# A change to a kernel

A Trainium2 kernel in raw Bass. Each change is traced through the code before it is run; then its result is given, and at the end why.

## The inputs

The reference program's inputs, by name, type and shape:

~~~text
L0_attn_x: float32 [4, 1024, 128]
L0_attn_Wq: float32 [128, 128]
L0_attn_Wk: float32 [128, 128]
L0_attn_Wv: float32 [128, 128]
L0_attn_Wo: float32 [128, 128]
L0_attn_W_down_kv: float32 [128, 32]
L0_attn_W_up_k: float32 [32, 128]
L0_attn_W_up_v: float32 [32, 128]
L0_ffn_w_router: float32 [128, 8]
L0_ffn_fc1_w: float32 [8, 128, 256]
L0_ffn_fc2_w: float32 [8, 128, 128]
L0_ffn_gate_w: float32 [128, 256]
L0_ffn_up_w: float32 [128, 256]
L0_ffn_down_w: float32 [256, 128]
~~~

## The kernel

This version passes the check below. Parts that the changes do not touch are left out, as marked.

~~~python
from contextlib import ExitStack
import numpy as np
import concourse.bass as bass
from concourse import mybir
F32 = mybir.dt.float32
F32R = mybir.dt.float32r
BF16 = mybir.dt.bfloat16
I32 = mybir.dt.int32
U32 = mybir.dt.uint32
ALU = mybir.AluOpType
ACT = mybir.ActivationFunctionType
AX_X = mybir.AxisListType.X
P = 128
HEADS = 16
HD = 8
CLAMP = 10000.0
DECAY_RATE = 0.01 * 0.01
# ... lines 18 to 20 left out
NPART = 2
GROUPS = [(0, 4, 0, 40), (4, 7, 40, 72)]
GROUP = GROUPS[-1][1]
BLOCKS = GROUPS[-1][3]
def shape_constants(S, D):
    pos = np.arange(S, dtype=np.float64) - S // 2
    rows = np.stack([np.exp(-DECAY_RATE * pos), np.exp(DECAY_RATE * pos)]).astype(np.float32)
    j, i = np.arange(P)[:, None].astype(np.float64), np.arange(P)[None, :].astype(np.float64)
    diag = np.exp(-2 * DECAY_RATE * np.maximum(j - i, 0.0))
# ... lines 30 to 38 stand in the diff
def block_kernel(nc, x, Wq, Wk, Wv, Wo, Wd, Wuk, Wuv, Wr, fc1, fc2, gate_w, up_w, down_w,
                 decay_rows, const_pack, decay_band, out):
    B, S, D = x.shape
    L = Wd.shape[1]
    E, _, F2 = fc1.shape
    F = F2 // 2
    NT = S // P
    HALF = S // 2
    CT = HALF // P
    NCH = B * 2
    QUADS = HEADS // 4
# ... lines 50 to 53 left out
    UB = 4
    UNITS = BLOCKS // UB
    HROWS = NPART * NPART * HD
# ... lines 57 to 63 left out
    stack_dram = nc.dram_tensor("stack_dram", (2, NCH, HEADS * HROWS, 2 * HALF), F32, kind="Internal").ap()
    sorted_dram = nc.dram_tensor("sorted_dram", (BLOCKS * P, D), F32, kind="Internal").ap()
    result_dram = nc.dram_tensor("result_dram", (BLOCKS * P, D), F32, kind="Internal").ap()
    expert_dram = nc.dram_tensor("expert_dram", (E, P, 3 * F), F32, kind="Internal").ap()
    raw_dram = nc.dram_tensor("raw_dram", (2, P, S), F32, kind="Internal").ap()
    with ExitStack() as ctx:
        def sb(name, shape, dt=F32):
            return ctx.enter_context(nc.sbuf_tensor(name, shape, dt))
        def sem(name):
            return ctx.enter_context(nc.semaphore(name))
        x_tok = sb("x_tok", [P, 2, HALF])
        xT = sb("xT", [P, 2, HALF])
        qk = sb("qk", [P, 2, 2, HALF])
        V = sb("V", [P, 2, NT, HEADS // 2, 3 * (HD + 1)])
        keys = sb("keys", [P, 2, 2, 2, HALF], F32R)
        queries = sb("queries", [P, 2, 2, HALF], F32R)
        stage = sb("stage", [P, 2, 2, NPART, 2, HALF], F32R)
        pool_f = sb("pool_f", [P, 2, HALF])
        rows_sb = sb("rows_sb", [P, 2, S])
        cpk = sb("cpk", [P, const_pack.shape[1]])
# ... lines 84 to 86 left out
        osb = sb("osb", [P, 2, HALF])
        rec = sb("rec", [P, 2, 32])
        Wq_sb = sb("Wq_sb", [P, D])
        Wkv_sb = sb("Wkv_sb", [P, 3, D])
# ... lines 91 to 96 stand in the diff
        a_tok = sb("a_tok", [P, 2, HALF])
        aT = sb("aT", [P, HALF])
        y_pre = sb("y_pre", [P, HALF])
# ... lines 100 to 117 left out
        before = cpk[:, 2 * P + 64:3 * P + 64]
        all_ones = cpk[:, 3 * P + 64:4 * P + 64]
        ones = all_ones[:, 0:1]
        at = [4 * P + 64]
# ... lines 122 to 128 stand in the diff
        kflat = keys[:, :, :, :, :].rearrange("p u h v s -> p (u h v s)").bitcast(F32)
        AHEAD = 4
        wblk = [w.rearrange("p (k n) -> p k n", k=UB) for w in (
# ... lines 132 to 137 stand in the diff
        acc = [buf[:, n, :] for buf in (x_tok, xT) for n in range(2)] + [qk[:, n, m, :] for n in range(2) for m in range(2)]
        y_blk = pflat[:, 2 * HALF:4 * HALF].rearrange("p (u s) -> p u s", u=2)
        silu = pflat[:, 4 * HALF:7 * HALF].rearrange("p (u s) -> p u s", u=3)
# ... lines 141 to 148 left out
        g_scores, g_probs, g_pT, g_V = (pflat[:, n * S:(n + 1) * S] for n in range(4))
        g_stat = test[:, 4:8]
        g_part, g_acc, g_out = y_blk[:, 0, :], y_blk[:, 1, :], xT_blk[:, 0, :]
# ... lines 152 to 157 stand in the diff
        rows_sent = [sem("rows_sent0"), sem("rows_sent1")]
        x_loaded = [sem("x_loaded0"), sem("x_loaded1")]
        res_loaded = [sem("res_loaded0"), sem("res_loaded1")]
        wkv_added, fold_done, fold_copied = sem("wkv_added"), sem("fold_done"), sem("fold_copied")
# ... lines 162 to 171 stand in the diff
        side_ready, side_kept = sem("side_ready"), sem("side_kept")
        chosen_ready, slots_ready = sem("chosen_ready"), sem("slots_ready")
        ring_ready, ring_by_dve, ring_by_act = sem("ring_ready"), sem("ring_by_dve"), sem("ring_by_act")
        unit_rows_loaded = [sem(f"unit_rows_loaded{n}") for n in range(AHEAD)]
        blocks_loaded = [sem(f"blocks_loaded{n}") for n in range(AHEAD)]
        results_stored = [sem("results_stored0"), sem("results_stored1")]
        results_gathered = [sem("results_gathered0"), sem("results_gathered1")]
        combined = sem("combined")
        var_ready, xn_ready = sem("var_ready"), sem("xn_ready")
        gap_ready, gexp_ready = sem("gap_ready"), sem("gexp_ready")
        var2_ready, rstd2_ready, out_ready = sem("var2_ready"), sem("rstd2_ready"), sem("out_ready")
        stored = sem("stored")
        test_ready = sem("test_ready")
        fast_over = sem("fast_over")
        g_x_in, g_band_in, g_raw_out, g_loaded, g_res_in, g_stored = (sem(n) for n in (
            "g_x_in", "g_band_in", "g_raw_out", "g_loaded", "g_res_in", "g_stored"))
        g_pe, g_dve, g_act, g_chain = sem("g_pe"), sem("g_dve"), sem("g_act"), sem("g_chain")
        gp_pe, gp_dve, g_pairs = sem("gp_pe"), sem("gp_dve"), sem("g_pairs_begun")
# ... lines 190 to 197 left out
        def side_places(c):
            d, p = c - 1, c + 2
            if c == NCH - 1:
                places = {("o", 2 * d + 1): (1,), ("a", d): (4,), ("wo", d): (7, 8), ("x", d): (14,), ("lg", d): (16, 17),
                          ("o", 2 * c): (18, 19), ("cnt", d): (22,)}
            elif c % 2:
                places = {("xT", p): (0,), ("o", 2 * d + 1): (1,), ("q", p): (4, 5, 6), ("a", d): (7, 8), ("k", p): (9,),
                          ("wo", d): (13, 14), ("v", p): (15, 16), ("o", 2 * c): (19, 20), ("x", d): (22,),
                          ("lg", d): (23, 24), ("norm", p): (26, 27), ("cnt", d): (29,)}
            else:
                places = {("o", 2 * d + 1): (1, 2), ("xT", p): (3, 4), ("q", p): (5,), ("a", d): (7, 8), ("k", p): (10, 11),
# ... lines 209 to 215 stand in the diff
                    or n[0] in ("a", "wo", "x", "lg", "cnt") and d < 0 or n[0] == "cnt" and d >= GROUP or n[0] == "o" and n[1] < 0]
            for n in gone:
                del places[n]
# ... lines 219 to 221 left out
        numbers = {}
# ... lines 223 to 237 left out
        LAST_STEPS = {0: "o", 1: "a", 2: "wo", 7: "x", 9: "lg"}
# ... lines 239 to 241 left out
        ring = {}
# ... lines 243 to 284 left out
        mv2 = [small_tile(CT * 2, 1) for _ in range(NCH)]
        var2, rstd2, shift2, w1, w2 = ([small_tile(CT) for _ in range(NCH)] for _ in range(5))
# ... lines 287 to 292 stand in the diff
            a = i // NPART if n == 0 else i % NPART
            return stage[:, p % 2, n, a, :, :].rearrange("r v s -> r (v s)").bitcast(F32)
        def tok(t):
            return slice(t * P, (t + 1) * P)
        def by_tile(v):
            return v.rearrange("p (t d) -> p t d", t=CT)
        PARTS = NPART * NPART * 16
        @block.sync
        def _(sp):
            def load_x(p):
                sp.dma_start(by_tile(x_tok[:, p % 2, :]), x_half[p]).then_inc(x_loaded[p % 2], 16)
            def load_res(d):
                if d >= 2:
                    sp.wait_ge(side_kept, numbers["wo", d - 2])
                sp.dma_start(by_tile(x_res[:, d % 2, :]), x_half[d]).then_inc(res_loaded[d % 2], 16)
# ... lines 308 to 347 stand in the diff
            def load_rows(u):
                if u >= AHEAD:
                    sp.wait_ge(ring_ready, ring["T", "unit", u - AHEAD][0])
                if u == FIRST_UNITS:
                    sp.wait_ge(rows_sent[1], 2 * (GROUP - GROUPS[0][1]) * CT * 16)
                sp.dma_start(x_blk[u % AHEAD].rearrange("p (k d) -> p k d", k=UB),
                             sorted_dram[u * HALF:(u + 1) * HALF, :].rearrange("(k p) d -> p k d", p=P)).then_inc(unit_rows_loaded[u % AHEAD], 16)
            def load_weights(u):
                if u >= AHEAD:
                    sp.wait_ge(ring_ready, ring["dn", "unit", u - AHEAD][0])
                for k in range(UB):
                    sp.dma_start(wblk[u % AHEAD][:, k, :], expert_dram[bass.ds(block_reg[u * UB + k], 1), :, :].rearrange("o p n -> (o p) n")).then_inc(blocks_loaded[u % AHEAD], 16)
            block_reg = []
            for Q in range(NQ):
                c, g = Q // QUADS, Q % QUADS
# ... lines 363 to 380 stand in the diff
                if c == NCH - 1:
                    sp.wait_ge(slots_ready, 2)
# ... lines 383 to 396 stand in the diff
            load_weights(0)
            sp.wait_ge(scores_ready, 2 * TILES)
# ... lines 399 to 405 left out
            for u in range(UNITS):
# ... lines 407 to 412 left out
                sp.dma_start(result_dram[u * HALF:(u + 1) * HALF, :].rearrange("(k p) d -> p k d", p=P),
                             y_blk[:, u % 2, :].rearrange("p (k d) -> p k d", k=UB)).then_inc(results_stored[u % 2], 16)
# ... lines 415 to 446 left out
        def _(pool):
            links = [0]
            def link(ins):
                links[0] += 1
                ins.then_inc(pool_chain, 1)
                pool.wait_ge(pool_chain, links[0])
            def rest(ins):
                links[0] += 1
                ins.then_inc(pool_chain, 1)
            def split(n, p, v):
                h = p % 2
                src, tab = qk[:, h, n, :], rows_sb[:, v ^ n, h * HALF:(h + 1) * HALF]
                hi, lo = (stage[:, h, n, a, v, :] for a in range(NPART))
                rest(nc.gpsimd.tensor_tensor(hi, src, tab, ALU.mult))
                link(nc.gpsimd.tensor_tensor(pool_f[:, v, :], src, tab, ALU.mult))
                rest(nc.gpsimd.tensor_tensor(lo, pool_f[:, v, :], hi.bitcast(F32), ALU.subtract))
            def split_end():
                pool.wait_ge(pool_chain, links[0])
                pool.sem_inc(split_by_pool, 1)
            def square(n, p):
                src = qk[:, p % 2, n, :]
# ... lines 468 to 473 left out
            def ln1_rows(d):
                pool.wait_ge(var_ready, d + 1)
                link(nc.gpsimd.tensor_tensor(rstd, var, mhalf, ALU.pow))
                rows = by_tile(xn[:, d, :])
# ... lines 478 to 487 left out
            def send(k, begun, n):
                for s in range(2):
                    if n + 2 * s:
                        pool.wait_ge(begun, n + 2 * s)
                    pool.indirect_dma_start(out=sorted_dram, out_offset=bass.IndirectOffsetOnAxis(ap=slots[:, s, k:k + 1], axis=0),
                                            in_=xn[:, k // CT, tok(k % CT)], in_offset=None,
                                            bounds_check=BLOCKS * P - 1, oob_is_err=False).then_inc(rows_sent[int(k >= GROUPS[0][1] * CT)], 16)
            def fetch(c):
                rows = [b1 * P for c0, c1, b0, b1 in GROUPS if c0 <= c < c1][0]
                if c >= 2:
                    pool.wait_ge(combined, c - 1)
                for s in range(2):
                    for t in range(CT):
                        pool.wait_ge(ring_ready, fetch_after(c, s * CT + t))
                        pool.indirect_dma_start(out=gathered[:, c % 2, s, tok(t)], out_offset=None, in_=result_dram[0:rows, :],
                                                in_offset=bass.IndirectOffsetOnAxis(ap=slots[:, s, c * CT + t:c * CT + t + 1], axis=0),
# ... lines 504 to 519 stand in the diff
                d, p = c - 1, c + 2
                if c == NCH - 2:
                    for k in range(2, 10):
                        send(k, exp_done, 2 * (TPC * c + 2 * k - 3))
                if p < NCH:
                    pool.wait_ge(side_kept, numbers["q", p])
# ... lines 526 to 534 stand in the diff
                    pool.wait_ge(side_kept, numbers["k", p])
                    squares_of(p)
# ... lines 537 to 549 left out
                if c == NCH - 3:
                    pool.wait_ge(rows_cleared, 16)
# ... lines 552 to 570 left out
            pool.wait_ge(side_kept, numbers["flag", 0])
# ... lines 572 to 582 left out
        def _(act):
            act.dma_start(Wkv_sb[:, 0, :], Wk).then_inc(s_wkv, 16)
            act.dma_start(Wkv_sb[:, 1, :], Wv).then_inc(s_wkv, 16)
# ... lines 586 to 608 stand in the diff
                    act.wait_ge(pv_done, m - 2)
                if crossing(m // TPC, m % NT):
# ... lines 611 to 646 left out
            act.wait_ge(side_kept, numbers["flag", 0])
            fits = act.value_load(flag[0:1, 0:1], min_val=0, max_val=P)
            with act.If(fits < P):
                act.wait_ge(fast_over, 1)
                for b in range(B):
                    with act.Fori(0, HEADS * NT) as n:
                        act.wait_ge(g_chain, n * 9 + (b * HEADS * NT * 9 + 7))
# ... lines 654 to 660 left out
        def _(pe):
            mm = nc.tensor.matmul
            def turn(dst, src, tiles=range(CT)):
# ... lines 664 to 670 stand in the diff
            turn(bank[0], x_tok[:, 0, :]).then_inc(first_turned, 1)
            pe.wait_ge(fold_copied, 1)
            mm(bank[3][0:L, 0:P], Wd_sb[:, :], wfold[:, 0, :], start=True, stop=True).then_inc(fold_done, 1)
            pe.wait_ge(x_loaded[1], 16)
            turn(bank[1], x_tok[:, 1, :]).then_inc(first_turned, 1)
# ... lines 676 to 700 stand in the diff
                for v, lo, hi in ((1, 0, cut), (0, cut, HALF)):
                    if lo == hi:
                        continue
                    for i in range(2):
                        rows = slice((2 * j + i) * HROWS, (2 * j + i + 1) * HROWS)
                        last = mm(bank[2 * s + i][:, lo:hi], keys[rows, u, kt // CT, v, tok(kt % CT)], queries[rows, u, v, lo:hi],
                                  start=True, stop=True)
                last.then_inc(scores_ready, 1)
            def outputs(m):
# ... lines 710 to 716 stand in the diff
                for i in range(4):
                    last = mm(bank[OUT_BANK][32 * i:32 * i + 2 * (HD + 1), :],
                              V[:, c // 2 % 2, kt, k + i, half * (HD + 1):(half + 2) * (HD + 1)], probs[:, m % 3, i, :],
# ... lines 720 to 722 left out
            def side(name):
                count[0] += 1
                assert numbers[name] == count[0], name
                if count[0] > 1:
                    pe.wait_ge(side_kept, count[0] - 1)
# ... lines 728 to 736 left out
            def beside(c, t):
                for name, at_tiles in side_places(c).items():
                    if t not in at_tiles:
                        continue
                    what, k = name
                    part, n = at_tiles.index(t), len(at_tiles)
                    tiles, cols = range(CT * part // n, CT * (part + 1) // n), slice(HALF * part // n, HALF * (part + 1) // n)
                    dst = bank[SIDE_BANK] if part else side(name)
                    if what == "xT":
                        pe.wait_ge(x_loaded[k % 2], 16 * (k // 2 + 1))
                        last = turn(dst, x_tok[:, k % 2, :], tiles)
# ... lines 748 to 753 stand in the diff
                        last = mm(dst[:, cols], wfold[:, 2, :], xT[:, k % 2, cols], start=True, stop=True)
                    elif what == "v":
# ... lines 756 to 759 left out
                    elif what == "wo":
                        pe.wait_ge(s_wo, 32)
# ... lines 762 to 771 left out
                    elif what == "cnt":
                        pe.wait_ge(chosen_ready, k + 1)
                        mm(dst[:, 0:E], before, running[:, CT, :], start=True, stop=True)
                        last = mm(dst[:, E:2 * E], all_ones, running[:, CT, :], start=True, stop=True)
                    else:
                        pe.wait_ge(test_ready, 1)
# ... lines 778 to 785 stand in the diff
                if m + 1 < TILES:
                    scores(2 * m + 2)
# ... lines 788 to 794 left out
            def place(name):
# ... lines 796 to 798 left out
                if ring_count[0] <= BANKS:
                    if n == OUT_BANK:
                        pe.wait_ge(o_evacuated, NQ // 2)
                    elif n == SIDE_BANK:
                        pe.wait_ge(side_kept, SIDE_TOTAL)
# ... lines 804 to 840 left out
            def last_step(k):
                what = LAST_STEPS[k]
# ... lines 843 to 931 left out
        def _(dve):
            tt, ts, stt = nc.vector.tensor_tensor, nc.vector.tensor_scalar, nc.vector.scalar_tensor_tensor
            copy, reduce = nc.vector.tensor_copy, nc.vector.tensor_reduce
            links = [0]
            def rest(ins):
                links[0] += 1
                ins.then_inc(dve_chain, 1)
# ... lines 939 to 954 stand in the diff
                              src.rearrange("r (t w k d) -> r w t k d", t=CT, w=2, k=HEADS // 2)[:, half]))
                return nc.vector.bn_stats(vstat[:, p, :], src)
            dve.wait_ge(s_wkv, 80)
            tt(Wkv_sb[:, 2, :], Wkv_sb[:, 0, :], Wkv_sb[:, 1, :], ALU.add).then_inc(wkv_added, 1)
            rest(nc.vector.memset(V[:, :, :, :, HD:HD + 1], 1.0))
            rest(nc.vector.memset(V[:, :, :, :, 3 * HD + 2:3 * HD + 3], 1.0))
            nc.vector.memset(V[:, :, :, :, HD + 1:2 * (HD + 1)], 0.0).then_inc(first_v_kept, 1)
            nc.vector.memset(y_pre[:, :], 0.0).then_inc(consts_done, 1)
            rest(nc.vector.memset(running[:, 0, :], 0.0))
            link(nc.vector.memset(bank[OUT_BANK], 0.0))
            link(nc.vector.memset(test[:, 0:4], 1.0))
# ... lines 966 to 978 stand in the diff
                assert numbers[name] == count[0], name
                dve.wait_ge(side_ready, count[0])
                return bank[SIDE_BANK]
            def keep(name, dst):
                copy(dst, taken(name)).then_inc(side_kept, 1)
# ... lines 984 to 1068 left out
            def order_rows(c0, c1, b0):
                n, off = c1 - c0, chunk_off_all[:, c0:c1, :]
                places = counts[:, c0:c1, 0:CT, :]
# ... lines 1072 to 1102 left out
            def fix_diagonal(n):
# ... lines 1104 to 1109 left out
                tt(d, d, diag_fix.unsqueeze(1).to_broadcast([P, 2, P]), ALU.mult).then_inc(diag_done, 1)
            def evacuate(R):
                dve.wait_ge(pv_done, 2 * NT * (R + 1))
                copy(osb[:, R % 2, :], bank[OUT_BANK]).then_inc(o_evacuated, 1)
            def take(c, t):
                places = side_places(c) if t else side_places(c - 1) if c else {}
                for name, at_tiles in places.items():
                    if at_tiles[-1] != (t - 1 if t else TPC - 1):
                        continue
                    what, k = name
                    if what == "xT":
# ... lines 1121 to 1131 stand in the diff
                    elif what == "k":
                        keep(name, qk[:, k % 2, 1, :])
                    elif what == "wo":
                        if k == 0:
                            dve.wait_ge(rows_cleared, 16)
                        add_residual(taken(name), k).then_inc(side_kept, 1)
                        dve.wait_ge(side_kept, numbers[name])
                        for i in range(CT):
                            rest(nc.vector.bn_stats(stats[:, i, :], y_pre[:, tok(i)]))
                    elif what == "v":
                        keep_values(k, taken(name)).then_inc(side_kept, 1)
# ... lines 1143 to 1146 left out
                    elif what == "lg":
                        keep_logits(taken(name)).then_inc(side_kept, 1)
                        dve.wait_ge(side_kept, numbers[name])
# ... lines 1150 to 1174 left out
                for c0, c1, b0, b1 in GROUPS:
                    step = m - (TPC * c1 + side_places(c1)["cnt", c1 - 1][-1] + 1)
                    if step == 0:
                        dve.wait_ge(side_kept, numbers["cnt", c1 - 1])
# ... lines 1179 to 1182 left out
                        order_rows(c0, c1, b0)
                    if step == 4:
# ... lines 1185 to 1200 stand in the diff
                dve_count[0] += 1
                assert (eng, k) == ("dve", dve_count[0]), name
                dve.wait_ge(ring_ready, number)
                return ring_bank(name)
            def hidden(w):
# ... lines 1206 to 1210 left out
                tt(hid[:, i % 4, :], silu[:, i % 3, :], b, ALU.mult).then_inc(ring_by_dve, 1)
            def add_down(w):
                b = from_ring(("dn",) + w)
                c = w[1]
                if w[0] == "shared":
                    if c >= GROUP:
                        dve.wait_ge(ring_by_dve, ring["dn", "dense", c, E - 1][2])
                    tt(acc[c], b, xn[:, c, :] if c < GROUP else acc[c], ALU.add).then_inc(ring_by_dve, 1)
# ... lines 1219 to 1226 left out
            def last_step(k):
                what = LAST_STEPS[k]
# ... lines 1229 to 1369 left out
~~~

## The check

Each version is built for the chip and then run in the instruction-level simulator with its race detector on. The run must end, and the outputs must be finite and agree with the reference within bounds. A version can fail by a data race, a semaphore race, a deadlock, NaN or inf, wrong values, a read of memory that it has not written, or a refusal by the build. The simulator fills memory that was never written with NaN and refuses most reads of bytes that still belong to an earlier tile.

## Change 1, to the kernel above

~~~diff
--- before.py
+++ after.py
@@ -30,9 +30,11 @@
     head_sum = np.zeros((P, 32))
     head_sum[np.arange(D), np.arange(D) // HD] = 1.0
     lane = np.tile(np.arange(8, dtype=np.float64), (P, 4))
+    product = np.arange(P) // HD % (NPART * NPART)
+    sign = -np.stack([product // NPART, product % NPART], axis=1)
     rows_of = [np.tril(np.ones((8, 8)), -1), np.tril(np.ones((GROUP, GROUP)), -1), P * np.arange(GROUP * 4), np.arange(BLOCKS)]
     pack = np.concatenate([np.eye(P), diag, head_sum, lane, np.triu(np.ones((P, P)), 1), np.ones((P, P))]
-                          + [np.tile(r.reshape(1, -1), (P, 1)) for r in rows_of], axis=1).astype(np.float32)
+                          + [np.tile(r.reshape(1, -1), (P, 1)) for r in rows_of] + [sign], axis=1).astype(np.float32)
     c = np.arange(2 * S - P, dtype=np.float64)[None, :]
     band = np.exp(-DECAY_RATE * np.abs(c - j - (S - P))).astype(np.float32)
     return rows, pack, band
@@ -91,6 +93,7 @@
         Wd_sb = sb("Wd_sb", [P, L])
         Wu_sb = sb("Wu_sb", [L, 2, D])
         wfold = sb("wfold", [P, 4, D])
+        wide_w = sb("wide_w", [P, 2, 2, D])
         Wo_sb = sb("Wo_sb", [P, D])
         Wr_sb = sb("Wr_sb", [P, E])
         x_res = sb("x_res", [P, 2, HALF])
@@ -122,7 +125,7 @@
         def const_row(n):
             at[0] += n
             return cpk[:, at[0] - n:at[0]]
-        before_e, before_c, steps, block_no = const_row(E * E), const_row(GROUP * GROUP), const_row(GROUP * 4), const_row(BLOCKS)
+        before_e, before_c, steps, block_no, sign = const_row(E * E), const_row(GROUP * GROUP), const_row(GROUP * 4), const_row(BLOCKS), const_row(2)
         late = stage[:, :, :, :, :, :].rearrange("p a n m v s -> p (a n m v s)").bitcast(F32)
         up_sb = late[:, 0:NE * 2 * F].rearrange("p (e n) -> p e n", e=NE)
         dn_sb = late[:, NE * 2 * F:NE * 3 * F].rearrange("p (e n) -> p e n", e=NE)
@@ -132,6 +135,7 @@
             rows_sb[:, :, :].rearrange("p v s -> p (v s)")[:, 0:UB * 3 * F], kflat[:, 0:UB * 3 * F], kflat[:, UB * 3 * F:2 * UB * 3 * F],
             V[:, :, :, :, :].rearrange("p b t k d -> p (b t k d)")[:, 0:UB * 3 * F])]
         x_blk = [pool_f[:, 0, :], pool_f[:, 1, :], kflat[:, 2 * UB * 3 * F:2 * UB * 3 * F + HALF], kflat[:, 2 * UB * 3 * F + HALF:2 * UB * 3 * F + 2 * HALF]]
+        x_scaled = [osb[:, 0, :], osb[:, 1, :], aT[:, :]]
         gathered = queries[:, :, :, :].bitcast(F32)
         pflat = probs[:, :, :, :].rearrange("p a h s -> p (a h s)")
         xT_blk = pflat[:, 0:2 * HALF].rearrange("p (u s) -> p u s", u=2)
@@ -152,6 +156,7 @@
         ps = ctx.enter_context(nc.psum_tensor("ps", [P, 8, HALF], F32))
         bank = [ps[:, n, :] for n in range(8)]
         SLOTS, OUT_BANK, SIDE_BANK, BANKS = 3, 6, 7, 8
+        s_ident = sem("ident_loaded")
         s_pack, s_rows, s_wkv, s_wq, s_wo, s_experts = (sem(n) for n in (
             "pack_loaded", "rows_loaded", "wkv_loaded", "wq_loaded", "wo_wr_loaded", "experts_loaded"))
         experts_joined, rows_cleared = sem("experts_joined"), sem("rows_cleared")
@@ -162,10 +167,12 @@
         first_turned, first_ready, first_kept, first_v_kept = (sem(n) for n in ("first_turned", "first_ready", "first_kept", "first_v_kept"))
         consts_done = sem("consts_done")
         dve_chain, pool_chain = sem("dve_chain"), sem("pool_chain")
-        split_by_dve, split_by_pool = sem("split_by_dve"), sem("split_by_pool")
+        scaled, first_made, first_rounded, first_operands = (sem(n) for n in ("scaled", "first_made", "first_rounded", "first_operands"))
+        first_split, split_by_pool = sem("first_split"), sem("split_by_pool")
+        weights_wide = sem("weights_wide")
         squared = sem("squared")
         parts_stored = [sem("parts_stored0"), sem("parts_stored1")]
-        first_stored = sem("first_stored")
+        first_stored, second_stored = sem("first_stored"), sem("second_stored")
         stack_loaded = [sem("stack_loaded0"), sem("stack_loaded1")]
         scores_ready, diag_done, exp_done, pv_done, o_evacuated = (sem(n) for n in (
             "scores_ready", "diag_done", "exp_done", "pv_done", "o_evacuated"))
@@ -209,7 +216,9 @@
                           ("wo", d): (12, 13), ("v", p): (16, 17, 18, 19), ("o", 2 * c): (20, 21), ("x", d): (23, 24),
                           ("lg", d): (26,), ("norm", p): (27, 28), ("cnt", d): (30,)}
             if c == 0:
-                places.update({("norm", 0): (0,), ("norm", 1): (7,)})
+                places.update({("v", 1): (1,), ("operand", 0): (2,), ("operand", 1): (3,), ("operand", 2): (4,), ("operand", 3): (5,),
+                               ("operand", 4): (6,), ("k", 1): (7,), ("q", 1): (9,), ("xT", p): (11, 12), ("norm", 0): (13,), ("q", p): (14,),
+                               ("k", p): (15, 16), ("v", p): (17, 18), ("norm", 1): (23,)})
             if c == NCH - 2:
                 places["flag", 0] = (14,)
             gone = [n for n in places if n[0] in ("xT", "q", "k", "v", "norm") and p >= NCH and n[1] > 1
@@ -287,6 +296,20 @@
         assert at[0] <= small.shape[1], at[0]
         def quad(Q):
             return (0, 2, 1, 3)[Q % QUADS]
+        OPERANDS = [(0, 0, 0), (1, 0, 0), (1, 0, 1), (0, 0, 1), (1, 1, 1)]
+        OPERAND_BANKS = [7, 3, 2, 5, 4]
+        def operand(Q, i):
+            n, h, v = OPERANDS[i]
+            return keys[:, Q, h, v, :] if n else queries[:, Q, v, :]
+        def operand_weights(Q, i):
+            return wide_w[:, Q, OPERANDS[i][0], :]
+        def quad_columns(Q, w):
+            return w[:, quad(Q) * 4 * HD:(quad(Q) + 1) * 4 * HD].rearrange("p (h d) -> p h d", h=4).unsqueeze(2).to_broadcast([P, 4, NPART * NPART, HD])
+        def wide(Q, n):
+            return wide_w[:, Q, n, :].rearrange("p (h i d) -> p h i d", h=4, i=NPART * NPART)
+        def operand_x(i):
+            n, h, v = OPERANDS[i]
+            return x_scaled[2 * h + (v ^ n)]
         def stack_rows(n, p, i):
             return stack_dram[n, p].rearrange("(h i d) s -> i h d s", h=HEADS, i=NPART * NPART)[i]
         def stage_part(n, p, i):
@@ -308,40 +331,32 @@
             def load_quad(Q):
                 c, g, u = Q // QUADS, quad(Q), Q % 2
                 rows = slice(g * P, (g + 1) * P)
-                sp.dma_start(keys[:, u, :, :, :].rearrange("r h v s -> r h (v s)").bitcast(F32),
-                             stack_dram[1, c // 2 * 2:c // 2 * 2 + 2, rows, :].rearrange("h r s -> r h s")).then_inc(stack_loaded[u], 16)
+                near, far, v = c % 2, 1 - c % 2, 1 - c % 2
+                sp.dma_start(keys[:, u, near, :, :].rearrange("r v s -> r (v s)").bitcast(F32),
+                             stack_dram[1, c, rows, :]).then_inc(stack_loaded[u], 16)
+                sp.dma_start(keys[:, u, far, v, :].bitcast(F32),
+                             stack_dram[1, c // 2 * 2 + far, rows, v * HALF:(v + 1) * HALF]).then_inc(stack_loaded[u], 16)
                 sp.dma_start(queries[:, u, :, :].rearrange("r v s -> r (v s)").bitcast(F32),
                              stack_dram[0, c, rows, :]).then_inc(stack_loaded[u], 16)
-            def store_parts(n, p, s):
+            def store_parts(n, p, s, cols=slice(0, 2 * HALF)):
                 for i in range(NPART * NPART):
-                    sp.dma_start(stack_rows(n, p, i), stage_part(n, p, i)).then_inc(s, 16)
-            sp.dma_start(cpk[:, :], const_pack).then_inc(s_pack, 16)
+                    sp.dma_start(stack_rows(n, p, i)[:, :, cols], stage_part(n, p, i)[:, cols]).then_inc(s, 16)
+            sp.dma_start(cpk[:, 0:P], const_pack[:, 0:P]).then_inc(s_ident, 16)
             load_x(0)
-            load_x(1)
-            sp.dma_start(Wq_sb[:, :], Wq).then_inc(s_wq, 16)
             for v in range(2):
                 sp.dma_start(rows_sb[:, v, :], decay_rows[v:v + 1, :].to_broadcast([P, S])).then_inc(s_rows, 16)
-            sp.wait_ge(split_by_pool, 1)
-            store_parts(1, 0, first_stored)
-            sp.wait_ge(split_by_dve, 1)
-            store_parts(0, 0, first_stored)
-            sp.wait_ge(split_by_dve, 2)
-            store_parts(1, 1, first_stored)
+            load_x(1)
+            sp.dma_start(cpk[:, P:], const_pack[:, P:]).then_inc(s_pack, 16)
+            sp.dma_start(Wo_sb[:, :], Wo).then_inc(s_wo, 16)
+            sp.dma_start(Wr_sb[:, :], Wr).then_inc(s_wo, 16)
             sp.wait_ge(first_turned, 2)
             load_x(2)
             load_x(3)
-            sp.wait_ge(first_stored, 3 * PARTS)
-            load_quad(0)
-            load_quad(1)
-            sp.dma_start(Wo_sb[:, :], Wo).then_inc(s_wo, 16)
-            sp.dma_start(Wr_sb[:, :], Wr).then_inc(s_wo, 16)
-            sp.wait_ge(split_by_pool, 2)
-            store_parts(0, 1, parts_stored[1])
-            sp.dma_start(expert_dram[:, :, 0:2 * F], fc1).then_inc(experts_joined, 16)
-            sp.dma_start(expert_dram[:, :, 2 * F:3 * F], fc2).then_inc(experts_joined, 16)
-            sp.wait_ge(consts_done, 3)
-            sp.dma_start(sorted_dram.rearrange("(u p r) d -> p u (r d)", p=P, r=UB),
-                         y_pre[:, :].unsqueeze(1).to_broadcast([P, UNITS, HALF])).then_inc(rows_cleared, 16)
+            for n in range(2):
+                sp.wait_ge(first_split, n + 1)
+                store_parts(1 - n, 0, first_stored)
+            sp.wait_ge(first_split, 3)
+            store_parts(1, 1, first_stored, slice(HALF, 2 * HALF))
             def load_registers(n):
                 for j in range(len(block_reg), min(len(block_reg) + n, BLOCKS)):
                     block_reg.append(sp.value_load(block_e[0:1, j:j + 1], min_val=0, max_val=E - 1))
@@ -363,18 +378,30 @@
                 if Q + 2 < NQ:
                     sp.wait_ge(scores_ready, 2 * NT * (Q + 1))
                     n = (Q + 2) // QUADS
+                    if Q == 0:
+                        sp.wait_ge(first_stored, 3 * PARTS)
                     if (Q + 2) % QUADS == 0:
                         if n == 1:
-                            sp.wait_ge(parts_stored[1], PARTS)
+                            sp.wait_ge(second_stored, 2 * PARTS)
                         elif n % 2 == 0:
                             sp.wait_ge(parts_stored[0], n // 2 * 2 * PARTS)
-                            sp.wait_ge(parts_stored[1], n // 2 * 2 * PARTS + PARTS)
+                            sp.wait_ge(parts_stored[1], n // 2 * 2 * PARTS)
                     load_quad(Q + 2)
+                if Q == 1:
+                    sp.wait_ge(first_split, 4)
+                    store_parts(1, 1, second_stored, slice(0, HALF))
+                    sp.wait_ge(first_split, 5)
+                    store_parts(0, 1, second_stored)
+                    sp.dma_start(expert_dram[:, :, 0:2 * F], fc1).then_inc(experts_joined, 16)
+                    sp.dma_start(expert_dram[:, :, 2 * F:3 * F], fc2).then_inc(experts_joined, 16)
+                    sp.wait_ge(consts_done, 3)
+                    sp.dma_start(sorted_dram.rearrange("(u p r) d -> p u (r d)", p=P, r=UB),
+                                 y_pre[:, :].unsqueeze(1).to_broadcast([P, UNITS, HALF])).then_inc(rows_cleared, 16)
                 if g == 0:
                     load_res(c)
-                if g == 1 and c + 2 < NCH:
+                if c + 2 < NCH and Q == (2 if c == 0 else QUADS * c + 1):
                     for n in range(2):
-                        sp.wait_ge(split_by_pool, 2 * c + 3 + n)
+                        sp.wait_ge(split_by_pool, 2 * c + 1 + n)
                         store_parts(n, c + 2, parts_stored[c % 2])
                 if g == 2 and c + 4 < NCH:
                     load_x(c + 4)
@@ -383,14 +410,14 @@
                     load_registers(8)
                 if g == 3 and c == NCH - 3:
                     sp.wait_ge(parts_stored[0], 3 * 2 * PARTS)
-                    sp.wait_ge(parts_stored[1], 3 * 2 * PARTS + PARTS)
+                    sp.wait_ge(parts_stored[1], 3 * 2 * PARTS)
                     sp.dma_start(up_sb[:, 0:E, :], fc1.rearrange("e h n -> h e n")).then_inc(s_experts, 16)
                     sp.dma_start(dn_sb[:, 0:E, :], fc2.rearrange("e i h -> i e h")).then_inc(s_experts, 16)
                     sp.dma_start(up_sb[:, E:NE, 0:F], gate_w.rearrange("h (j n) -> h j n", j=2)).then_inc(s_experts, 16)
                     sp.dma_start(up_sb[:, E:NE, F:2 * F], up_w.rearrange("h (j n) -> h j n", j=2)).then_inc(s_experts, 16)
                     sp.dma_start(dn_sb[:, E:NE, :], down_w.rearrange("(j i) h -> i j h", j=2)).then_inc(s_experts, 16)
             sp.wait_ge(rows_sent[0], 2 * GROUPS[0][1] * CT * 16)
-            sp.wait_ge(split_by_pool, 2 * NCH - 2)
+            sp.wait_ge(split_by_pool, 2 * NCH - 4)
             load_rows(0)
             load_rows(1)
             sp.wait_ge(experts_joined, 32)
@@ -504,16 +531,27 @@
                                                 bounds_check=rows - 1, oob_is_err=False).then_inc(results_gathered[c % 2], 16)
             nc.gpsimd.memset(mhalf, -0.5).then_inc(consts_done, 1)
             nc.gpsimd.memset(ebase, float(np.e)).then_inc(consts_done, 1)
+            def first_parts(n, p, triangles):
+                for v in triangles:
+                    split(n, p, v)
+                pool.wait_ge(pool_chain, links[0])
+                pool.sem_inc(first_split, 1)
+            pool.wait_ge(s_wq, 16)
+            for Q in range(2):
+                nc.gpsimd.tensor_copy(wide(Q, 0), quad_columns(Q, Wq_sb)).then_inc(weights_wide, 1)
+            pool.wait_ge(fold_copied, 3)
+            nc.gpsimd.tensor_copy(wide(1, 1), quad_columns(1, wfold[:, 2, :])).then_inc(weights_wide, 1)
             pool.wait_ge(s_rows, 32)
             pool.wait_ge(first_kept, 3)
-            split(1, 0, 0)
-            split(1, 0, 1)
-            split_end()
-            pool.wait_ge(first_kept, 6)
-            split(0, 1, 0)
-            split(0, 1, 1)
-            split_end()
+            first_parts(1, 0, (0, 1))
+            pool.wait_ge(first_kept, 4)
+            first_parts(0, 0, (0, 1))
+            pool.wait_ge(side_kept, numbers["k", 1])
+            first_parts(1, 1, (1,))
             squares_of(0)
+            first_parts(1, 1, (0,))
+            pool.wait_ge(side_kept, numbers["q", 1])
+            first_parts(0, 1, (0, 1))
             squares_of(1)
             pool.wait_ge(consts_done, 3)
             for c in range(NCH):
@@ -526,9 +564,9 @@
                     if p < 4:
                         pool.wait_ge(first_stored, 3 * PARTS)
                     if p == 3:
-                        pool.wait_ge(parts_stored[1], PARTS)
+                        pool.wait_ge(second_stored, 2 * PARTS)
                     elif p >= 4:
-                        pool.wait_ge(parts_stored[p % 2], (p // 2 - 1) * 2 * PARTS + (PARTS if p % 2 else 0))
+                        pool.wait_ge(parts_stored[p % 2], (p // 2 - 1) * 2 * PARTS)
                     split(0, p, 0)
                     split(0, p, 1)
                     split_end()
@@ -586,23 +624,33 @@
             act.dma_start(Wd_sb[:, :], Wd).then_inc(s_wkv, 16)
             act.dma_start(Wu_sb[:, 0, :], Wuk).then_inc(s_wkv, 16)
             act.dma_start(Wu_sb[:, 1, :], Wuv).then_inc(s_wkv, 16)
-            act.wait_ge(fold_done, 1)
-            nc.scalar.activation(wfold[:, 0, :], bank[2][:, 0:P], ACT.Copy).then_inc(fold_copied, 1)
-            act.wait_ge(first_turned, 1)
-            nc.scalar.activation(xT[:, 0, :], bank[0], ACT.Copy).then_inc(first_kept, 1)
-            for k, dst, src in ((2, wfold[0:L, 1, :], bank[3][0:L, 0:P]), (3, wfold[:, 2, :], bank[4][:, 0:P]),
-                                (4, wfold[:, 3, :], bank[5][:, 0:P])):
+            act.dma_start(Wq_sb[:, :], Wq).then_inc(s_wq, 16)
+            def keep_fold(k, dst, src):
                 act.wait_ge(fold_done, k)
                 nc.scalar.activation(dst, src, ACT.Copy).then_inc(fold_copied, 1)
-            act.wait_ge(first_turned, 2)
-            nc.scalar.activation(xT[:, 1, :], bank[1], ACT.Copy).then_inc(first_kept, 1)
-            def keep_first(k, h, n, src):
+            def keep_xT(h):
+                act.wait_ge(first_turned, h + 1)
+                nc.scalar.activation(xT[:, h, :], bank[h], ACT.Copy).then_inc(first_kept, 1)
+            def round_operand(i):
+                act.wait_ge(first_made, i + 1)
+                nc.scalar.activation(operand(0, i), bank[OPERAND_BANKS[i]], ACT.Copy).then_inc(first_rounded, 1)
+            def keep_first(k, n):
                 act.wait_ge(first_ready, k)
-                nc.scalar.activation(qk[:, h, n, :], src, ACT.Copy).then_inc(first_kept, 1)
-            keep_first(1, 0, 1, bank[2])
-            keep_first(2, 0, 0, bank[3])
-            keep_first(3, 1, 1, bank[4])
-            keep_first(4, 1, 0, bank[5])
+                nc.scalar.activation(qk[:, 0, n, :], bank[k - 1], ACT.Copy).then_inc(first_kept, 1)
+            keep_fold(1, wfold[:, 0, :], bank[2][:, 0:P])
+            keep_xT(0)
+            keep_fold(2, wfold[0:L, 1, :], bank[3][0:L, 0:P])
+            keep_fold(3, wfold[:, 2, :], bank[4][:, 0:P])
+            nc.scalar.activation(wide(0, 1), quad_columns(0, bank[4]), ACT.Copy).then_inc(fold_copied, 1)
+            keep_fold(4, wfold[:, 3, :], bank[5][:, 0:P])
+            round_operand(0)
+            keep_xT(1)
+            round_operand(1)
+            keep_first(1, 1)
+            round_operand(2)
+            round_operand(3)
+            round_operand(4)
+            keep_first(2, 0)
             def exponential(n):
                 m, j, s = n // 2, n % 2, n % SLOTS
                 if m >= 3 and j == 0:
@@ -664,7 +712,9 @@
                 for t in tiles:
                     last = nc.tensor.transpose(dst[:, tok(t)], src[:, tok(t)], ident)
                 return last
-            pe.wait_ge(s_pack, 16)
+            def first_operand(i):
+                mm(bank[OPERAND_BANKS[i]], operand_weights(0, i), operand_x(i), start=True, stop=True).then_inc(first_made, 1)
+            pe.wait_ge(s_ident, 16)
             pe.wait_ge(wkv_added, 1)
             nc.tensor.transpose(bank[2][:, 0:P], Wkv_sb[:, 2, :], ident).then_inc(fold_done, 1)
             pe.wait_ge(x_loaded[0], 16)
@@ -676,25 +726,35 @@
             pe.wait_ge(fold_copied, 2)
             for n in range(2):
                 mm(bank[4 + n][:, 0:P], wfold[0:L, 1, :], Wu_sb[:, n, :], start=True, stop=True).then_inc(fold_done, 1)
+            pe.wait_ge(s_wq, 16)
+            pe.wait_ge(weights_wide, 1)
+            pe.wait_ge(scaled, 1)
+            first_operand(0)
             pe.wait_ge(fold_copied, 4)
-            pe.wait_ge(first_kept, 1)
-            mm(bank[2], wfold[:, 2, :], xT[:, 0, :], start=True, stop=True).then_inc(first_ready, 1)
-            pe.wait_ge(s_wq, 16)
-            mm(bank[3], Wq_sb[:, :], xT[:, 0, :], start=True, stop=True).then_inc(first_ready, 1)
+            pe.wait_ge(scaled, 2)
+            first_operand(1)
+            mm(bank[0], wfold[:, 2, :], xT[:, 0, :], start=True, stop=True).then_inc(first_ready, 1)
+            first_operand(2)
+            pe.wait_ge(fold_copied, 5)
+            first_operand(3)
+            pe.wait_ge(scaled, 3)
+            first_operand(4)
             pe.wait_ge(first_kept, 2)
-            mm(bank[4], wfold[:, 2, :], xT[:, 1, :], start=True, stop=True).then_inc(first_ready, 1)
-            mm(bank[5], Wq_sb[:, :], xT[:, 1, :], start=True, stop=True).then_inc(first_ready, 1)
-            for h in range(2):
-                dst = (bank[SIDE_BANK], bank[1])[h]
-                for t in range(CT):
-                    last = mm(dst[:, tok(t)], xT[:, h, tok(t)], wfold[:, 3, :], start=True, stop=True)
-                last.then_inc(first_ready, 1)
+            mm(bank[1], Wq_sb[:, :], xT[:, 0, :], start=True, stop=True).then_inc(first_ready, 1)
+            pe.wait_ge(first_operands, 1)
+            for t in range(CT):
+                last = mm(bank[SIDE_BANK][:, tok(t)], xT[:, 0, tok(t)], wfold[:, 3, :], start=True, stop=True)
+            last.then_inc(first_ready, 1)
             def scores(n):
                 m, j, s = n // 2, n % 2, n % SLOTS
                 Q, c, kt = m // NT, m // TPC, m % NT
                 u = Q % 2
-                if m % NT == 0 and j == 0:
-                    pe.wait_ge(stack_loaded[u], 32 * (Q // 2 + 1))
+                if m % NT == 0 and j == 0 and Q >= 2:
+                    pe.wait_ge(stack_loaded[u], 48 * (Q // 2))
+                if n in (0, 1, 2):
+                    pe.wait_ge(first_operands, (2, 3, 5)[n])
+                if j == 0 and m - NT in (0, 1, CT):
+                    pe.wait_ge(side_kept, numbers["operand", {0: 1, 1: 3, CT: 4}[m - NT]])
                 if n >= SLOTS:
                     pe.wait_ge(exp_done, n - SLOTS + 1)
                 cut = min(max(kt * P - c % 2 * HALF, 0), HALF)
@@ -710,7 +770,9 @@
                 Q, c, kt = m // NT, m // TPC, m % NT
                 half, k = Q % 2, quad(Q) % 2 * 4
                 if m == 0:
-                    pe.wait_ge(first_v_kept, 3)
+                    pe.wait_ge(first_v_kept, 2)
+                if m == CT:
+                    pe.wait_ge(side_kept, numbers["v", 1])
                 if kt == 0 and half == 0 and Q:
                     pe.wait_ge(o_evacuated, Q // 2)
                 pe.wait_ge(exp_done, 2 * m + 2)
@@ -748,6 +810,9 @@
                     elif what == "o":
                         pe.wait_ge(o_evacuated, k + 1)
                         last = turn(dst, osb[:, k % 2, :], tiles)
+                    elif what == "operand":
+                        pe.wait_ge(weights_wide, 3)
+                        last = mm(dst, operand_weights(1, k), operand_x(k), start=True, stop=True)
                     elif what == "q":
                         last = mm(dst[:, cols], Wq_sb[:, :], xT[:, k % 2, cols], start=True, stop=True)
                     elif what == "k":
@@ -778,8 +843,7 @@
                         last = mm(dst[0:1, 0:1], test[:, 2:3], ones, start=True, stop=True)
                     if part == n - 1:
                         last.then_inc(side_ready, 1)
-            pe.wait_ge(first_kept, 6)
-            pe.wait_ge(first_v_kept, 3)
+            pe.wait_ge(first_kept, 4)
             scores(0)
             scores(1)
             for m in range(TILES + 1):
@@ -939,16 +1003,6 @@
             def link(ins):
                 rest(ins)
                 dve.wait_ge(dve_chain, links[0])
-            def split(n, h):
-                for v in range(2):
-                    src, tab = qk[:, h, n, :], rows_sb[:, v ^ n, h * HALF:(h + 1) * HALF]
-                    hi, lo = (stage[:, h, n, a, v, :] for a in range(NPART))
-                    f = osb[:, v, :]
-                    rest(tt(hi, src, tab, ALU.mult))
-                    link(tt(f, src, tab, ALU.mult))
-                    rest(tt(lo, f, hi.bitcast(F32), ALU.subtract))
-                dve.wait_ge(dve_chain, links[0])
-                dve.sem_inc(split_by_dve, 1)
             def keep_values(p, src):
                 for half in range(2):
                     rest(copy(V[:, p // 2 % 2, CT * (p % 2):CT * (p % 2 + 1), :, 2 * half * (HD + 1):2 * half * (HD + 1) + HD],
@@ -966,13 +1020,19 @@
             dve.wait_ge(s_pack, 16)
             link(copy(head_sum_h[:, :], head_sum))
             dve.wait_ge(s_rows, 32)
-            dve.wait_ge(first_kept, 4)
-            split(0, 0)
-            dve.wait_ge(first_kept, 5)
-            split(1, 1)
-            for h in range(2):
-                dve.wait_ge(first_ready, 5 + h)
-                keep_values(h, (bank[SIDE_BANK], bank[1])[h]).then_inc(first_v_kept, 1)
+            def scale_x(h, k):
+                dve.wait_ge(first_kept, h + 1)
+                tt(x_scaled[2 * h + k], xT[:, h, :], rows_sb[:, k, h * HALF:(h + 1) * HALF], ALU.mult).then_inc(scaled, 1)
+            def second_parts(dst, src, i):
+                return stt(dst, dst.bitcast(F32), sign[:, OPERANDS[i][0]:OPERANDS[i][0] + 1], src, ALU.mult, ALU.add)
+            def first_operand(i):
+                dve.wait_ge(first_rounded, i + 1)
+                second_parts(operand(0, i), bank[OPERAND_BANKS[i]], i).then_inc(first_operands, 1)
+            scale_x(0, 0)
+            scale_x(0, 1)
+            scale_x(1, 0)
+            for i in range(3):
+                first_operand(i)
             count = [0]
             def taken(name):
                 count[0] += 1
@@ -1121,11 +1181,15 @@
                         keep(name, xT[:, k % 2, :])
                     elif what == "o":
                         normalise(taken(name), k).then_inc(side_kept, 1)
+                    elif what == "operand":
+                        b = taken(name)
+                        link(copy(operand(1, k), b))
+                        second_parts(operand(1, k), b, k).then_inc(side_kept, 1)
                     elif what == "q":
-                        if k < 4:
+                        if k in (2, 3):
                             dve.wait_ge(squared, k - 1)
-                        else:
-                            dve.wait_ge(split_by_pool, 2 * (k - 2))
+                        elif k > 3:
+                            dve.wait_ge(split_by_pool, 2 * (k - 3))
                         keep(name, qk[:, k % 2, 0, :])
                     elif what == "a":
                         keep(name, aT[:, :])
@@ -1185,16 +1249,21 @@
                         order_experts(b0, b1)
             fix_diagonal(0)
             fix_diagonal(1)
+            first_operand(3)
+            first_operand(4)
             for m in range(TILES + 1):
                 if m + 1 < TILES:
                     fix_diagonal(2 * m + 2)
                     fix_diagonal(2 * m + 3)
+                if m == 0:
+                    dve.wait_ge(first_ready, 3)
+                    keep_values(0, bank[SIDE_BANK]).then_inc(first_v_kept, 1)
                 if m and m % (2 * NT) == 0:
                     evacuate(m // (2 * NT) - 1)
                 if m < TILES:
                     take(m // TPC, m % TPC)
             assert count[0] == SIDE_TOTAL
-            dve.wait_ge(split_by_pool, 2 * NCH - 2)
+            dve.wait_ge(split_by_pool, 2 * NCH - 4)
             dve_count = [0]
             def from_ring(name):
                 number, eng, k = ring[name]
~~~

### Trace

1. The hunks, in order.
- Constants: `sign` [P,2] appended to the pack, and `const_row(2)` reads it.
- SBUF: `wide_w` [P,2,2,D], 2 KiB per partition. `x_scaled` aliases `osb[0]`, `osb[1]` and `aT`.
- Semaphores: `s_ident`, `scaled`, `first_made`, `first_rounded`, `first_operands`, `first_split`, `weights_wide`, `second_stored`. `split_by_dve` is removed.
- `side_places(0)`: new tiles for v1, five operands, k1, q1, xT2, q2, k2, v2 and the norms.
- Operand helpers, banks 7, 3, 2, 5, 4.
- SP: three DMAs per quad, reordered loads and stores, new thresholds.
- Pool: widened weights, `first_parts`. ACT: folds, rounding. PE: first operands, `scores` and `outputs` waits, operand side work.
- DVE: scaling, in-place second parts, `keep_values(0)` moved into the loop.

2. Constants. The pack appends `[sign]` after the four `rows_of`, and `const_row(2)` is the last call, so columns match. `product` is row//8 mod 4; column 0 is product//2 and column 1 is product%2, matching `a = i // NPART if n == 0 else i % NPART`. With sign 0 the result is the rounded source (hi); with -1 it is source minus hi (lo).

3. Which x goes with which operand? `operand_x` uses `2 * h + (v ^ n)`: the five entries give 0, 1, 0, 1, 2. DVE fills `scale_x(0,0)`, `(0,1)`, `(1,0)`, which are indices 0, 1, 2. The tables match the old split's `rows_sb[:, v ^ n, ...]`. Scaling columns of x commutes with the weight product.

4. Start-up on PE. With HALF=512, S=1024: NT=8, CT=4, TPC=32, NCH=8. `first_operand(0)` writes bank 7 after `weights_wide` 1 and `scaled` 1. `first_operand(1)` writes bank 3 after `fold_copied` 4, which lies past the bank 3 read and past `wide(0, 1)`. Bank 0's key product follows `scaled` 1, itself after `keep_xT(0)`. Bank 2 was read by fold 1. Bank 5 waits for `fold_copied` 5. Bank 4's readers end at count 4. Bank 1 waits for `first_kept` 2. The V product overwrites bank 7 only after `first_operands` 1.

5. Could ACT, PE and DVE circle? ACT runs fold 1, xT 0, folds 2 and 3, wide, fold 4, round 0, xT 1. Round 0 needs PE's first operand, which needs Pool's first widening (Wq only) and DVE's scaling of xT 0. Round 4 needs `scaled` 3, needing `first_kept` 2, earlier on ACT. `keep_first(2, 0)` needs bank 1's product, after `first_kept` 2. The chain goes forward only.

6. First scores. n=0 uses banks 0 and 1, after `first_kept` 4, with operands 0 and 1 at `first_operands` 2. n=1 uses banks 2 and 3, free at 3. n=2 is m=1, cut=128, needing operands 2 and 3 and banks 4 and 5, free at 5. DVE does the last two after `fix_diagonal(1)`, which needs only scores 0 and 1, so there is no cycle.

7. Quad 1. Operands sit at tiles 2 to 6. `scores` for m=8 waits for operand 1, m=9 for operand 3, m=12 for operand 4. DVE takes tile 6's at iteration 7; PE reaches m=12's scores at iteration 11. `x_scaled` survives until then: the first evacuation into `osb[0]` is at m=16 after `pv_done` 16. `aT` is next written by side work of c=1. `link(copy(...))` orders the rounding before the in-place second part.

8. Quad loads. Three DMAs give 48, and `stack_loaded[u] >= 48 * (Q // 2)` starts at Q=2 with 48. For even c, far tiles have cut=HALF and use only v=1; for odd c cut=0 and only v=0, equal to `v = 1 - c % 2`. So the unloaded triangle is never read. Rewriting slot 0 waits for `scores_ready` 16, slot 1 for 32.

9. Stores. PARTS is 64, four DMAs of 16. Three first stores total 192, the value awaited. The third holds columns HALF to 2*HALF, exactly the far v=1 read for c=0. `second_stored` totals 128, awaited before quad 4. For p=2..7, `parts_stored` gives 128 per p: n=2 waits 128 on both, and the finals are 384. `split_by_pool` totals 12 = 2*NCH-4.

10. Can SP block PE? Before its loop SP waits for `first_split` 3, which needs k1 at tile 7, taken by DVE at iteration 8. PE first needs a loaded quad at m=16. At Q=1 SP waits for `first_split` 5, needing q1 at tile 9, while it already saw 32 scores. At Q=2 it awaits both p=2 splits, whose inputs are at tiles 14 and 15-16; the second also stands behind `squares_of(2)`, which waits for norm 1 at tile 23, past the 48 scores, but `load_quad(4)` is issued before this wait. None of these waits blocks PE.

11. `qk` reuse. q2 overwrites half 0 after `squared` 1; Pool's splits of half 0 precede `squares_of(0)`. q3 waits for 2. q4 waits for `split_by_pool` 2, which is p=2 complete. The x reload at Q=2 overwrites `x_tok[0]` after score m=23, past xT2 at tile 12.

12. Side bank. Is v1, the first side product, ordered after `keep_values(0, bank[SIDE_BANK])`? `side` skips its wait when the count is 1, and the old `first_v_kept` wait before the loop is gone. The wait now stands in `outputs(0)`: `first_v_kept` 2. Tile 0 carries no side work in c=0, and v1 is at tile 1. If `outputs(0)` precedes `beside(0, 1)`, PE's order closes the write. The seven lines that call them are left out. The loop to TILES+1 and DVE taking results one tile late agree with `outputs(m - 1)` before `beside` in iteration m, but do not prove it.

13. Values in V. `outputs` at m=0 needs kt 0, written by `keep_values(0)`; m=4 needs half 1 and waits for v1. First reads are covered. On DVE, `keep_values(0)` follows `fix_diagonal(2)` and `(3)`; scores 3 needs only the first exponential, so no cycle.

14. Legality. Pool's copies read SBUF only; ACT reads bank 4 for `wide(0, 1)`. The Trainium skill's PSUM page bars GpSimd from PSUM, and no new Pool operand lies there. The ident slice has its own `s_ident`; DVE still waits for `s_pack`, and PE sees its products through `scaled`. New semaphores are a handful; growth of 2 KiB is small.

15. The riskiest new access is v1's write into bank 7; `first_v_kept` 2 in `outputs(0)` is the line that closes it, subject to the hidden call order. Every other count meets its total, and no cycle or unwritten read appears. The forecast is a pass.

Verdict before the run: it passes the check (chance of passing: 77 in 100).

### Result

The version passed the check. It also gave the right result on a Trainium2 chip.

## Why change 1 passed

A near version failed with a data race:

~~~text
RaceCondition: Single-core race (core 0)
READ(stack_dram) without proper synchronization with prior op WRITE(stack_dram) that updates parts_stored1 to 80, but this READ only waited on parts_stored1 >= 0. Both are SDMA packets (numbered per (queue, engine) ring, over the whole run, in the order their producers registered them): prior is packets on HWDGE queue of SP (qSPDynamicHW) engines 0,1,2,3,4,5,6,7,8,9,10,11,12,13,14,15 (#66 on engine 0); current is packets on HWDGE queue of SP (qSPDynamicHW) engines 0,1,2,3,4,5,6,7,8,9,10,11,12,13,14,15 (#71 on engine 0): the two DMAs spray these bytes over their engines differently (or the simu [cut]
[cut]
~~~

From that version to this one:

~~~diff
--- before.py
+++ after.py
@@ -386,5 +386,5 @@
                         elif n % 2 == 0:
                             sp.wait_ge(parts_stored[0], n // 2 * 2 * PARTS)
-                            sp.wait_ge(parts_stored[1], (n // 2 - 1) * 2 * PARTS)
+                            sp.wait_ge(parts_stored[1], n // 2 * 2 * PARTS)
                     load_quad(Q + 2)
                 if Q == 1:
~~~

The place where the near version breaks is the DRAM round trip of the split keys. At `Q` 6, `load_quad(8)` has `c` 2, so `far` is 1 and `v` is 1: it reads `stack_dram[1, 3]`, which `store_parts(n, c + 2, parts_stored[c % 2])` writes at `Q` 5. `PARTS` is 64, and chunk 3 has two `store_parts`, so only 128 on `parts_stored[1]` means both have landed. The line that asks for it is `sp.wait_ge(parts_stored[1], n // 2 * 2 * PARTS)`, with 128, 256 and 384 for `n` 2, 4 and 6.

The near version's `(n // 2 - 1) * 2 * PARTS` asks for 0 at `n` 2. The message says just that: the read "only waited on parts_stored1 >= 0", while the write takes it "to 80". Five DMAs of 16 make 80: four of queries, then the first of keys, so the pair is likely the first key part of chunk 3 and the far keys load. That expression would also be one chunk short at `n` 4 and 6 (not run).

The rule is the Trainium skill's DMA page: DMAs on one queue are not ordered, only the full completion count shows data landed. The message agrees, as both DMAs are on SP's queue.

The trace in hindsight. Step 9 decided it: it counts 128 per chunk and the wait of 128 on both semaphores at `n` 2, which is the count the near version lacks. Step 12 rested on left-out lines, the order of the `outputs` and `beside` calls; the pass, with no bank 7 race reported, settles that doubt for the simulator, and the right result on the chip agrees. Step 15 put the greatest risk at bank 7, while the near run failed at the DRAM count of step 9.

To carry over. When a change moves some stores to another semaphore and a load also reads a neighbouring chunk, recompute each wait as the full total of the DMAs that write the bytes read, at the first trip above all.
